# Two-pass graph convolution over 25,000 nodes with final row lookups

A Trainium2 kernel in raw Bass, and a series of changes to it. Each change is traced through the code, then its result is given.

The 250,000 edges are handled in 5 chunks of 50 batches, each batch holding 8 columns of 125 edges. In a sort batch the vector engine builds one-hots and reads ranks from `rank_ps`, the scalar engine scales `prt_onehot` rows into `piece`, and the tensor engine adds each column into `place_ps`. The general-purpose engine then gathers source rows from a table. For each of 61 visit batches per chunk the tensor engine multiplies gathered tiles by target one-hots into `visit_ps`, and the vector engine adds the products into `acc`; this is done in two passes with scaling and table writes between them. Counting semaphores order the engines, several of them starting from a credit that stands for free ring slots.

## The inputs

The reference program's inputs, by name, type and shape:

~~~text
r_input: int32 [512, 200]
L0_rec_input_timestamp: int32 [64, 200]
L0_rec_input_id: int32 [64]
L0_rec_edge_index: int32 [2, 250000]
L0_rec_emb: float32 [25000, 64]
L0_rec_W1: float32 [64, 128]
L0_rec_b1: float32 [128]
L0_rec_W2: float32 [128, 64]
L0_rec_b2: float32 [64]
~~~

## The kernel

This version passes the check below. Parts that the changes do not touch are left out, as marked.

~~~python
from contextlib import ExitStack
import concourse.bass as bass
from concourse import mybir
F32 = mybir.dt.float32
BF16 = mybir.dt.bfloat16
F16 = mybir.dt.float16
I32 = mybir.dt.int32
ALU = mybir.AluOpType
ACT = mybir.ActivationFunctionType
AX = mybir.AxisListType
P = 128
NODES, FEAT, HID, EDGES = 25000, 64, 128, 250000
LOOKUPS = 512 * 200
NT = -(-NODES // P)
BT = 2
NB = NT // BT
BN = BT * P
ET = 4
EN = ET * P
VP = 4
RW = 512
EP = 125
EC = EDGES // EP
CHUNKS = 5
W8 = 8
CB = EC // CHUNKS // W8
GB = -(-(EC // CHUNKS * EP) // (P * W8))
GT = GB * W8
CV = -(-(-(-(EC // CHUNKS * EP) // P) + NB - 1) // W8) * W8
VB = CV // W8
LAG = (W8 - 1 + NB - 1) // W8
RINGB = 16
RINGT = RINGB * W8
RECIPROCAL = (1 << 18) // RINGT + 1
SLOTS = NB * W8
RANKS = SLOTS // 2
CODE = 4096
HALF = CODE // 2
STEPS = 4
LOOPED = 11
OUT_TILES = LOOKUPS // P
OUT_GROUP = 20
OUT_GROUPS = OUT_TILES // OUT_GROUP
OUT_SLOTS = 8
GROUPS = NT // ET
CREDIT = 8
VISIT_CREDIT = 2 * W8
ADD_CREDIT = 2 * W8
TRING = 4
RING = 2 * W8
LATE_ADDS = (4, 5, 6, 7)
BEHIND = W8 + len(LATE_ADDS)
TURN = 2
AHEAD = 6
ON_ACT = (2, 5, 7)
ON_DVE = W8 - len(ON_ACT)
LOW = 2 * P
HIGH = NT // 2
HROW = LOW + 1 + W8
HISTW = W8 * (HROW + 1)
BY_SIGN = 3
BY_ONEHOT = W8 - BY_SIGN
SHARE = 4
NOWHERE = 600.0
MARK = 1 << 16
assert NT % ET == 0 and CV <= RW and CB * W8 * CHUNKS == EC and CB + TURN < VB and GROUPS % 2 and (VB - GROUPS) % 2 == 0 and CHUNKS * VB % 2 and NB == HIGH and BN == LOW
assert OUT_GROUPS * OUT_GROUP == OUT_TILES and OUT_SLOTS * OUT_GROUP <= NT
assert P * NT * RW < CODE * CODE and VB <= GB + LAG and GB == CB - 1 and RANKS <= 512 and W8 % SHARE == 0
assert all(t * RECIPROCAL >> 18 == t // RINGT for t in range(CHUNKS * GT)) and CHUNKS * GT * RECIPROCAL < 1 << 23
assert 3 * EC <= HISTW + CHUNKS * SLOTS <= RINGT * FEAT - SLOTS and RINGT <= P and CHUNKS * GB * P < 1 << 15
assert CV * P < MARK and MARK // P % RW == 0
assert CB % 2 == 0 and GROUPS == CB - 1 and LOOPED * STEPS + 4 == CB - 2
def dve_rank(k):
    return k - sum(m < k for m in ON_ACT)
def build(nc, r_input, edge_index, embT, W1T, b1, W2, b2, out):
    with ExitStack() as ctx:
        def sb(name, shape, dt):
            return ctx.enter_context(nc.sbuf_tensor(name, shape, dt))
        def sem(name):
            return ctx.enter_context(nc.semaphore(name))
        table = [nc.dram_tensor(f"table{r}", [P * NT, FEAT], F32).ap() for r in range(2)]
        lookup = nc.dram_tensor("lookup", [P * NT + P, FEAT], F32).ap()
        visits_dram = nc.dram_tensor("visits_dram", [2, CHUNKS, P * VP], I32).ap()
        acc = sb("acc", [P, NT, FEAT], F32)
        RINGW = RINGT * FEAT
# ... lines 86 to 114 left out
        DW = max(CV, CHUNKS * NB)
# ... lines 116 to 163 left out
        ps = ctx.enter_context(nc.psum_tensor("ps", [P, 8, 512], F32))
# ... lines 165 to 177 left out
        ask_loaded = sem("ask_loaded")
        emb_loaded = [sem(f"emb_loaded{k}") for k in range(2)]
        ints_made = sem("ints_made")
        triangles_made = sem("triangles_made")
# ... lines 182 to 184 left out
        w12_copied = sem("w12_copied")
        emb_multiplied = sem("emb_multiplied")
        emb_scaled = sem("emb_scaled")
        edge_step = sem("edge_step")
        edge_cast = sem("edge_cast")
        hist_onehots = sem("hist_onehots")
        rows_cleared = sem("rows_cleared")
        counters_set = sem("counters_set")
        sign_rows = sem("sign_rows")
        sign_copied = sem("sign_copied")
        group_step = sem("group_step")
        turned_degrees = sem("turned_degrees")
        counts_spread = sem("counts_spread")
        block_counts = sem("block_counts")
        counts_summed = sem("counts_summed")
        hist_added = sem("hist_added")
        chunk_counted = sem("chunk_counted")
        counts_copied = sem("counts_copied")
        deg_copied = sem("deg_copied")
# ... lines 204 to 227 left out
        distances = sem("distances")
        gathered = [sem(f"gathered_{which}") for which in ("even", "odd", "last")]
        landed_of = [sem(f"landed_of_{r}") for r in range(2)]
        waits_passed = sem("waits_passed")
# ... lines 232 to 234 left out
        first_written = sem("first_written")
        second_written = sem("second_written")
        ask_step = sem("ask_step")
        lookup_scaled = sem("lookup_scaled")
        lookup_written = sem("lookup_written")
        rows_fetched = [sem(f"rows_fetched{h}") for h in range(OUT_SLOTS)]
        out_written = [sem(f"out_written{h}") for h in range(OUT_SLOTS)]
        BATCHES = CHUNKS * VB
        GATHERS = CHUNKS * GB
        RANK = 5
        DEC = 9
        table_v = [t.rearrange("(p i) f -> p i f", p=P) for t in table]
        lookup_v = lookup[0:P * NT, :].rearrange("(p i) f -> p i f", p=P)
        ALONE = (CHUNKS - 1) * VB
        TILE_BATCH = 16 * W8
        PER_CHUNK = GB // 2
        def landed(r, c, b):
            if b == GB - 1:
                return gathered[2], TILE_BATCH * (r * CHUNKS + c + 1)
            return gathered[b % 2], TILE_BATCH * ((r * CHUNKS + c) * PER_CHUNK + b // 2 + 1)
        block = ctx.enter_context(nc.Block())
        @block.sync
        def _(sp):
# ... lines 258 to 261 left out
            sp.dma_start(b1_sb[:, :], b1.rearrange("(p a) -> p a", a=1)).then_inc(weights_loaded, 16)
            sp.dma_start(b2_rep[:, :], b2.rearrange("(a f) -> a f", a=1).broadcast_to([P, FEAT])).then_inc(weights_loaded, 16)
            for b in range(2):
                sp.dma_start(emb_sb[:, b, :], embT[:, b * EN:(b + 1) * EN]).then_inc(emb_loaded[b], 16)
            sp.dma_start(rows[0:EP, :], ei[0]).then_inc(rows_loaded, 16)
            def write_first():
                for s in range(GROUPS):
                    if s + 2 < GROUPS:
                        sp.wait_ge(emb_multiplied, s + 1)
                        sp.dma_start(emb_sb[:, s % 2, :], embT[:, (s + 2) * EN:(s + 3) * EN]).then_inc(emb_loaded[s % 2], 16)
                    sp.wait_ge(emb_scaled, s + 3)
                    sp.dma_start(table_v[0][:, s * ET:(s + 1) * ET, :], acc[:, s * ET:(s + 1) * ET, :]).then_inc(first_written, 16)
            sp.wait_ge(base_step, BASE_STEPS)
            for a in range(2):
# ... lines 276 to 279 left out
            def count_landings(r):
                for c in range(CHUNKS):
                    for b in range(GB):
                        sp.wait_ge(*landed(r, c, b))
                        sp.sem_inc(landed_of[r], P)
            write_first()
            count_landings(0)
            sp.wait_ge(pieces_ready, PIECE_CREDIT + CHUNKS * CB * 2 * W8)
            sp.dma_start(ask_i, r_input.rearrange("(p t) -> p t", p=P)).then_inc(ask_loaded, 16)
            count_landings(1)
# ... lines 290 to 297 left out
        def _(pool):
            pool.iota(ramp_i[:, :], pattern=[[1, RW]], base=0, channel_multiplier=0).then_inc(ints_made, 1)
            pool.memset(ones_f, 1.0).then_inc(ints_made, 1)
            pool.memset(zeros_f[:, :], 0.0).then_inc(ints_made, 1)
            pool.memset(zeros[:, :], 0.0).then_inc(ints_made, 1)
            pool.memset(ones[:, :], 1.0).then_inc(ints_made, 1)
            pool.memset(one_col[:, :], 1.0).then_inc(ints_made, 1)
# ... lines 305 to 320 left out
                def gather(place, t, batch):
                    pool.indirect_dma_start(
                        out=place, out_offset=None, in_=table[r],
                        in_offset=bass.IndirectOffsetOnAxis(ap=source[:, t:t + 1], axis=0)).then_inc(batch, 16)
# ... lines 325 to 353 left out
        def _(act):
            def twice(place, digits):
                return act.copy(place[0:EP, :].rearrange("p (e r) -> p e r", r=2),
                                digits[0:EP, :].unsqueeze(2).broadcast_to([EP, EC, 2]))
            act.wait_ge(ints_made, 10)
            act.copy(ramp[:, :], ramp_i[:, :]).then_inc(ramps_cast, 1)
            act.copy(visit_no[:, :], visit_no_i[:, :]).then_inc(ramps_cast, 1)
            act.wait_ge(edge_step, 1)
# ... lines 362 to 366 left out
            act.wait_ge(w12_done, 1)
            act.copy(w12[:, :], w_ps[0:FEAT, 0:FEAT]).then_inc(w12_copied, 1)
            act.copy(c_rep[:, :], w_ps[:, FEAT:2 * FEAT]).then_inc(w12_copied, 1)
            act.wait_ge(counters_set, 2)
            act.wait_ge(edge_step, HALF_STEP)
# ... lines 372 to 389 left out
            def scale_column(s, j, b):
                act.wait_ge(columns_placed, s * W8 + (j + 1))
                for k in range(2):
                    act.activation(piece[0:EP, k, j, :], prt_onehot[0:EP, b, j, :], ACT.Copy,
                                   scale=digit[k][0:EP, bass.ds(s * W8 + j, 1)]).then_inc(pieces_ready, 1)
            def act_onehot(g, k, odd):
                n = g * len(ON_ACT) + ON_ACT.index(k)
                act.wait_ge(act_onehots, n + 1)
                act.activation(distance[:, 0:BN], ramp[:, 0:BN], ACT.Abs, bias=target[:, bass.ds(g * W8 + k, 1)], scale=-1.0).then_inc(distances, 1)
                act.wait_ge(distances, n + 1)
                act.wait_ge(visits_multiplied, g * W8 + (k + 1 + VISIT_CREDIT - RING))
                act.activation(target_onehot[:, odd * W8 + k, :], distance[:, 0:BN], ACT.Relu, bias=one_col[:, 0:1],
                               scale=-1.0).then_inc(act_onehots, 1)
            def sort_batch(i, k):
                s, b = i * STEPS + k, k % 2
                act.wait_ge(rank_step, s * RANK + RANK)
                for j in range(W8):
                    scale_column(s, j, b)
            for s in range(STEPS):
                sort_batch(0, s)
            with act.Fori(1, LOOPED + 1) as i:
                for k in range(STEPS):
                    sort_batch(i, k)
            for s in range((LOOPED + 1) * STEPS, CB):
                sort_batch(*divmod(s, STEPS))
            def columns(s, b, between=None, odd=0):
                act.wait_ge(rank_step, s * RANK + RANK)
                for j in range(W8):
                    scale_column(s, j, b)
                    if between is not None and j in (2, 5):
                        act_onehot(between, ON_ACT[1 + j // 5], odd)
            def visit_batch(g, odd):
                for k in ON_ACT:
                    act_onehot(g, k, odd)
            def both(s, b, g, odd):
                act_onehot(g, ON_ACT[0], odd)
                columns(s, b, between=g, odd=odd)
            for s in range(CB, CB + AHEAD):
                columns(s, s % 2)
            for c in range(CHUNKS):
                g, s = c * VB, (c + 1) * CB + AHEAD
                act.wait_ge(decode_step, c * DEC + DEC)
                if c == CHUNKS - 1:
                    break
                at = CB - AHEAD
                with act.Fori(0, at // 2) as i:
                    for b in range(2):
                        both(s + i * 2 + b, b, g + i * 2 + b, (g + b) % 2)
# ... lines 438 to 443 left out
            def scale_block(r, n, by, step):
                act.load([ended_at], ends[0:1, bass.ds(n, 1)])
                act.reg_alu(end, ended_at, CODE - 1, ALU.bitwise_and)
                if r == 1:
                    act.reg_alu(end, end, BATCHES * W8, ALU.add)
                act.wait_ge(visits_added, end)
                act.wait_ge(constant_added, n * BT + (r * NT + BT))
                for k in range(BT):
                    tile = acc[:, bass.ds(n * BT + k, 1), :].rearrange("p a f -> p (a f)")
                    act.activation(tile, tile, ACT.Copy, scale=by[:, bass.ds(n * BT + k, 1)]).then_inc(step, 1)
            def store_pair(table, n, step, written):
                act.wait_ge(step, n * ET + ET)
                act.dma_start(table[:, bass.ds(n * ET, ET), :], acc[:, bass.ds(n * ET, ET), :]).then_inc(written, 16)
            for r, by, step, to, written in ((0, dtmp, scaled, table_v[1], second_written),
                                             (1, dinv, lookup_scaled, lookup_v, lookup_written)):
# ... lines 459 to 466 left out
            act.dma_start(lookup[P * NT:P * NT + P, :].rearrange("(a i) f -> a i f", a=1),
                          acc[lp:lp + 1, lt:lt + 1, :].broadcast_to([1, P, FEAT])).then_inc(lookup_written, 16)
        @block.tensor
        def _(pe):
            def clear(bank_ap):
                return pe.matmul(bank_ap, zeros[:, 0:P], zeros[:, 0:bank_ap.shape[1]], start=True, stop=False,
                                 skip_group_check=True)
            def add(dst, lhsT, rhs):
                return pe.matmul(dst, lhsT, rhs, start=False, stop=False, skip_group_check=True)
# ... lines 476 to 481 left out
            pe.matmul(w_ps[0:FEAT, 0:FEAT], w1_sb[:, :], w2_sb[:, :], start=True, stop=True)
            pe.matmul(w_ps[:, FEAT:2 * FEAT], b1_rep[:, :], w2_sb[:, :], start=True, stop=True).then_inc(w12_done, 1)
            pe.wait_ge(w12_copied, 2)
            pe.wait_ge(triangles_made, 5)
            pe.matmul(onehot_ps, zeros[:, 0:HIGH], ramp[:, 0:HROW], start=True, stop=False, skip_group_check=True)
            pe.matmul(sign_ps, zeros[:, 0:HIGH], ramp[:, 0:HROW], start=True, stop=False, skip_group_check=True)
            for c in range(CHUNKS):
                if c > 0:
                    pe.wait_ge(counts_copied, 2 * c)
                with pe.Fori(0, CB // 2) as i:
                    for b in range(2):
                        pe.wait_ge(hist_onehots, i * 4 + (c * (2 * CB) + 2 * b + 2))
                        for j in range(W8):
                            if j == BY_ONEHOT:
                                pe.wait_ge(sign_rows, i * (2 * BY_SIGN) + (c * (BY_SIGN * CB) + BY_SIGN * (b + 1)))
                            last = add(onehot_ps if j < BY_ONEHOT else sign_ps, hi_onehot[0:EP, b, j, 0:HIGH],
                                       lo_rows[0:EP, b, j, 0:HROW])
                        last.then_inc(hist_added, 1)
            pe.wait_ge(group_step, 2)
            for h in range(2):
                last = pe.matmul(deg_ps[:, h * HIGH:(h + 1) * HIGH], by_group[:, h * P:(h + 1) * P], identity[0:HIGH, 0:HIGH],
                                 start=True, stop=True)
            last.then_inc(turned_degrees, 1)
            for c in range(CHUNKS):
                pe.wait_ge(counts_spread, c + 1)
# ... lines 507 to 510 left out
                for h in range(2):
                    last = pe.matmul(count_ps[c % 2][:, h, :], ones_f[0:HIGH, :], seed[0:HIGH, c, h * RANKS:(h + 1) * RANKS],
                                     start=True, stop=True)
                last.then_inc(block_counts, 1)
            clear(rank_ps[:, 0, :])
            clear(rank_ps[:, 1, :]).then_inc(rank_zeroed, 1)
            halves = blk_onehot[:, :, :].rearrange("p (h j) n -> p h (j n)", h=2)
            def rank_before(s):
                pe.wait_ge(blk_onehots, s + 1)
                for h in range(2):
                    last = add(rank_ps[:, h, :], before[0:EP, :], halves[0:EP, h, :])
                last.then_inc(rank_summed, 1)
            def rank_rest(s):
                pe.wait_ge(rank_step, s * RANK + 1)
                for counted_by in (after, itself):
                    for h in range(2):
                        last = add(rank_ps[:, h, :], counted_by[0:EP, :], halves[0:EP, h, :])
                last.then_inc(rank_advanced, 1)
            def place_column(s, j):
                pe.wait_ge(pieces_ready, s * (2 * W8) + (2 * j + 2 + PIECE_CREDIT))
                pe.wait_ge(tcol_onehots, s * W8 + (j + 1))
                for k in range(2):
                    last = add(place_ps[k], piece[0:EP, k, j, :], tcol_onehot[0:EP, j % TRING, :])
                last.then_inc(columns_placed, 1)
            place_of = [pe.alloc_register(f"place_of_{k}") for k in range(W8)]
            needed = pe.alloc_register("needed")
            def load_places(r, g):
                pe.load(place_of, visits[1:2, bass.ds((g - r * BATCHES) * W8, W8)])
                pe.reg_alu(needed, place_of[W8 - 1], (1 << 15) - P, ALU.bitwise_and)
                pe.reg_alu(place_of[W8 - 1], place_of[W8 - 1], P - 1, ALU.bitwise_and)
            def wait_landed(r):
                pe.wait_ge(landed_of[r], needed)
            def multiply_visit(r, g, k, odd, alone=False):
                if alone:
                    pe.wait_ge(target_onehots, g * W8 + (k + 2 - ALONE * len(ON_ACT)))
                elif k in ON_ACT:
                    pe.wait_ge(act_onehots, g * len(ON_ACT) + (ON_ACT.index(k) + 2))
                else:
                    pe.wait_ge(target_onehots, g * ON_DVE + (dve_rank(k) + 2))
                if k % SHARE == 0:
                    pe.wait_ge(visits_added, g * W8 + (k + SHARE + ADD_CREDIT - RING))
                place = pe.snap(place_of[k], min_val=0, max_val=RINGT - 1)
                row = gath[:, bass.ds(place, 1), :].rearrange("p a f -> p (a f)")
                for n in range(BT):
                    last = pe.matmul(visit_ps[odd * W8 + k][:, n * FEAT:(n + 1) * FEAT], target_onehot[:, odd * W8 + k, n * P:(n + 1) * P], row,
                                     start=True, stop=True)
                last.then_inc(visits_multiplied, 1)
            def plain_batch(r, g, odd, alone=False):
                load_places(r, g)
                wait_landed(r)
                for k in range(W8):
                    multiply_visit(r, g, k, odd, alone)
            def turn_sources(c):
                pe.wait_ge(decode_step, c * DEC + DEC)
                pe.wait_ge(sources_ready, c + 1)
                for k in range(VP):
                    last = pe.matmul(turned_ps[:, k * P:(k + 1) * P], visit_source.rearrange("p (i k) -> p k i", k=VP)[:, k, :],
                                     identity[:, :], start=True, stop=True)
                last.then_inc(turned_made, 1)
            def pick_tiles(c):
                pe.wait_ge(turned_copied, c + 1)
                pe.wait_ge(visit_tiles, c * VP + VP)
                for k in range(VP):
                    last = pe.matmul(tiles_ps, turned[0:CV // VP, k * P:(k + 1) * P], visit_tile[0:CV // VP, k, :],
                                     start=(k == 0), stop=(k == VP - 1))
                last.then_inc(tiles_made, 1)
            def open_chunk(c):
                if c > 0:
                    pe.wait_ge(sources_ready, c + 1)
                for k in range(2):
                    clear(place_ps[k])
            pe.wait_ge(rank_seeded, 2)
            open_chunk(0)
            rank_before(0)
            rank_rest(0)
            def sort_batch(i, b):
                s = i * 2 + b
                rank_before(s + 1)
                place_column(s, 0)
                place_column(s, 1)
                rank_rest(s + 1)
                for j in range(2, W8):
                    place_column(s, j)
                    if j >= 2 + ET:
                        continue
                    if j == 2:
                        pe.wait_ge(emb_loaded[b], i * 16 + 16)
                        pe.wait_ge(emb_scaled, s + 1)
                    k = j - 2
                    last = pe.matmul(emb_ps[b][:, k * FEAT:(k + 1) * FEAT], emb_sb[:, b, k * P:(k + 1) * P], w12[:, :],
                                     start=True, stop=True)
                    if k == ET - 1:
                        last.then_inc(emb_multiplied, 1)
            def place_batch(s):
                rank_before(s + 1)
                for j in range(W8):
                    place_column(s, j)
                    if j == 1:
                        rank_rest(s + 1)
            def both(s, g, odd, more=True):
                load_places(0, g)
                if more:
                    rank_before(s + 1)
                wait_landed(0)
                for k in range(W8):
                    multiply_visit(0, g, k, odd)
                    place_column(s, k)
                    if more and k == 2:
                        rank_rest(s + 1)
            with pe.Fori(0, CB // 2 - 1) as i:
                for b in range(2):
                    sort_batch(i, b)
# ... lines 623 to 632 left out
            for c in range(CHUNKS - 1):
# ... lines 634 to 642 left out
                turn_sources(c + 1)
                for b in range(at, VB):
                    if c + 2 < CHUNKS and b == at + TURN:
                        open_chunk(c + 2)
                    if c + 2 < CHUNKS and at + TURN <= b < CB + TURN:
                        both(s + b - TURN, g + b, (g + b) % 2)
                    else:
                        plain_batch(0, g + b, (g + b) % 2)
                    if b == at:
                        pick_tiles(c + 1)
            def visit_chunk(r, c):
                g = (r * CHUNKS + c) * VB
                with pe.Fori(0, VB // 2) as i:
                    for b in range(2):
                        plain_batch(r, g + i * 2 + b, (g + b) % 2, alone=True)
                if VB % 2:
                    plain_batch(r, g + VB - 1, (g + VB - 1) % 2, alone=True)
            visit_chunk(0, CHUNKS - 1)
            for c in range(CHUNKS):
                visit_chunk(1, c)
        @block.vector
        def _(dve):
            dve.sem_inc(emb_scaled, 2)
            dve.sem_inc(pieces_ready, PIECE_CREDIT)
            dve.sem_inc(target_onehots, 1)
            dve.sem_inc(act_onehots, 1)
            dve.sem_inc(visits_added, ADD_CREDIT)
            dve.sem_inc(sources_ready, 1)
            def chain(step, first=0):
                n = [first]
                def link(ins):
                    n[0] += 1
                    ins.then_inc(step, 1)
                    dve.wait_ge(step, n[0])
                return link
            E = slice(0, EP)
# ... lines 679 to 695 left out
            step(dve.tensor_scalar(digit[1][E, :], digit[1][E, :], -float(HALF), None, ALU.add))
            def rows_equal(place, width, of_row, digits):
                pairs = [EP, digits.shape[1], width // 2, 2]
                return dve.tensor_tensor(place.rearrange("p j (w r) -> p j w r", r=2),
                                         of_row.rearrange("p (w r) -> p w r", r=2).unsqueeze(1).broadcast_to(pairs),
                                         digits.unsqueeze(2).broadcast_to(pairs), ALU.is_equal)
            dve.wait_ge(ramps_cast, 2)
            for b in range(2):
                dve.memset(lo_rows[:, b, :, :], 0.0).then_inc(rows_cleared, 1)
                dve.wait_ge(rows_cleared, b + 1)
                dve.tensor_tensor(lo_rows[:, b, :, LOW + 1:HROW], ramp[:, 0:W8].unsqueeze(1).broadcast_to([P, W8, W8]),
                                  ramp[:, 0:W8].unsqueeze(2).broadcast_to([P, W8, W8]), ALU.is_equal).then_inc(counters_set, 1)
            dve.tensor_scalar(identity[:, :], ramp[:, 0:P], float(VP), visit_no[:, 0:1], ALU.mult,
                              ALU.is_equal).then_inc(identity_made, 1)
# ... lines 710 to 747 left out
            def constant_tiles(r, row, n, done):
                dve.wait_ge(visits_added, done)
                for k in range(ET):
                    tile = acc[:, bass.ds(n * ET + k, 1), :].rearrange("p a f -> p (a f)")
                    dve.scalar_tensor_tensor(tile, row[:, :], deg[:, bass.ds(n * ET + k, 1)], tile, ALU.mult,
                                             ALU.add).then_inc(constant_added, 1)
                dve.wait_ge(constant_added, n * ET + (r * NT + ET))
            flat = tot.rearrange("p c n -> p (c n)")
            flat_i = tot_i.rearrange("p c n -> p (c n)")
# ... lines 757 to 812 left out
            def seed_ranks(c):
                dve.wait_ge(rank_advanced, c * CB + 1)
                for h in range(2):
                    half = slice(h * W8 // 2, (h + 1) * W8 // 2)
                    dve.scalar_tensor_tensor(rank_ps[:, h, :].rearrange("p (j n) -> p j n", n=NB),
                                             shift[:, c, :].unsqueeze(1).broadcast_to([P, W8 // 2, NB]), float(P),
                                             seed[:, c, :].rearrange("p (n j) -> p j n", j=W8)[:, half, :],
                                             ALU.mult, ALU.add).then_inc(rank_seeded, 1)
            def block_onehots(s):
                dve.wait_ge(rank_advanced, s + 1)
                rows_equal(blk_onehot[E, :, :], NB, ramp[E, 0:NB],
                           edge_hi[E, bass.ds(s * (2 * W8), 2 * W8)].rearrange("p (j r) -> p j r", r=2)).then_inc(blk_onehots, 1)
            def least_ranks(s):
                dve.wait_ge(rank_summed, s + 1)
                with nc.allow_low_precision(reason="a whole number"):
                    dve.tensor_reduce(place_i[E, 0, :].rearrange("p (h j) -> p h j", h=2),
                                      rank_ps[E, :, :].rearrange("p h (j n) -> p h j n", n=NB), AX.X,
                                      ALU.min).then_inc(rank_step, 1)
            def cut_places(s, b):
                dve.wait_ge(rank_step, s * RANK + 1)
                dve.tensor_scalar(place_i[E, 1, :], place_i[E, 0, :], P - 1, None, ALU.bitwise_and).then_inc(rank_step, 1)
                dve.tensor_scalar(tcol[E, b, :], place_i[E, 0, :], 7, RW - 1, ALU.logical_shift_right,
                                  ALU.bitwise_and).then_inc(rank_step, 1)
            def cast_places(s):
                dve.wait_ge(rank_step, s * RANK + 2)
                dve.tensor_copy(prt16[E, :, :], place_i[E, 1, :].unsqueeze(2).broadcast_to([EP, W8, 2])).then_inc(rank_step, 1)
            def partition_onehots(s, b):
                dve.wait_ge(rank_step, s * RANK + 4)
                dve.wait_ge(pieces_ready, s * (2 * W8) + (PIECE_CREDIT - 2 * W8))
                rows_equal(prt_onehot[E, b, :, :], P, ramp[E, 0:P], prt16[E, :, :]).then_inc(rank_step, 1)
            def column_onehot(s, j, b):
                dve.wait_ge(columns_placed, s * W8 + (j + 1 + CREDIT - TRING))
                dve.tensor_scalar(tcol_onehot[E, j % TRING, :], ramp[E, 0:CV], tcol[E, b, j:j + 1], None,
                                  ALU.is_equal).then_inc(tcol_onehots, 1)
            def load_blocks(r, g):
                dve.load(block_of, visits[0:1, bass.ds((g - r * BATCHES) * W8, W8)])
            def target_onehot_of(r, g, k, odd, alone=False):
                if not alone and k in ON_ACT:
                    return
                dve.wait_ge(visits_multiplied, g * W8 + (k + 1 + VISIT_CREDIT - RING))
                dve.tensor_scalar(target_onehot[:, odd * W8 + k, :], ramp[:, 0:BN], target[:, bass.ds((g - r * BATCHES) * W8 + k, 1)], None,
                                  ALU.is_equal).then_inc(target_onehots, 1)
            def add_visit(g, k, odd):
                if k % SHARE == 0:
                    dve.wait_ge(visits_multiplied, g * W8 + (k + SHARE + VISIT_CREDIT))
                dve.wait_ge(visits_added, g * W8 + (k + ADD_CREDIT))
                blk = dve.snap(block_of[k], min_val=0, max_val=NB - 1)
                dst = acc[:, bass.ds(blk * BT, BT), :]
                dve.tensor_tensor(dst, dst, visit_ps[odd * W8 + k].rearrange("p (n f) -> p n f", f=FEAT),
                                  ALU.add).then_inc(visits_added, 1)
            def visit_batch(r, g, odd, late=True, add=True, alone=True):
                for k in range(W8):
                    target_onehot_of(r, g, k, odd, alone)
                    if k < len(LATE_ADDS):
                        if late:
                            add_visit(g - 2, LATE_ADDS[k], odd)
                    elif add:
                        if k == len(LATE_ADDS):
                            load_blocks(r, g - 1)
                        add_visit(g - 1, k - len(LATE_ADDS), 1 - odd)
            def last_adds(r, g, odd):
                for k in LATE_ADDS:
                    add_visit(g - 1, k, 1 - odd)
                load_blocks(r, g)
                for k in range(W8):
                    add_visit(g, k, odd)
# ... lines 879 to 881 left out
                def link(ins):
                    n[0] += 1
                    ins.then_inc(decode_step, 1)
                    if n[0] < DEC:
                        dve.wait_ge(decode_step, c * DEC + n[0])
# ... lines 887 to 895 left out
            def spread_tiles(c):
                for k in range(VP):
                    dve.tensor_scalar(visit_tile[0:CV // VP, k, :], ramp[0:CV // VP, 0:GT], tile_of_flat[0:CV // VP, c * VP + k:c * VP + k + 1],
                                      None, ALU.is_equal).then_inc(visit_tiles, 1)
            def copy_turned(c):
                dve.wait_ge(turned_made, c + 1)
                dve.tensor_copy(turned[0:CV // VP, :], turned_ps).then_inc(turned_copied, 1)
            def copy_tiles(c):
                dve.wait_ge(tiles_made, c + 1)
                dve.tensor_copy(source[:, c * GT:(c + 1) * GT], tiles_ps).then_inc(sources_ready, 1)
            tile_of_flat = tile_of[:, :, :].rearrange("p c k -> p (c k)")
            dve.wait_ge(rank_zeroed, 1)
            dve.wait_ge(ramps_cast, 2)
            seed_ranks(0)
            def first_places(s):
                block_onehots(s)
                least_ranks(s)
                cut_places(s, 0)
                cast_places(s)
                partition_onehots(s, 0)
            first_places(0)
            def sort_batch(i, k, emb=True):
                s, b = i * STEPS + k, k % 2
                block_onehots(s + 1)
                if emb:
                    dve.wait_ge(emb_multiplied, s)
                    dve.tensor_tensor(acc[:, bass.ds((s - 1) * ET, ET), :], emb_ps[1 - b].rearrange("p (t f) -> p t f", f=FEAT),
                                      dinv[:, bass.ds((s - 1) * ET, ET)].unsqueeze(2).broadcast_to([P, ET, FEAT]),
                                      ALU.mult).then_inc(emb_scaled, 1)
                column_onehot(s, 0, b)
                column_onehot(s, 1, b)
                least_ranks(s + 1)
                column_onehot(s, 2, b)
                cut_places(s + 1, 1 - b)
                column_onehot(s, 3, b)
                cast_places(s + 1)
                partition_onehots(s + 1, 1 - b)
                for j in range(4, W8):
                    column_onehot(s, j, b)
            for s in range(STEPS):
                sort_batch(0, s, emb=s > 0)
            with dve.Fori(1, LOOPED + 1) as i:
                for k in range(STEPS):
                    sort_batch(i, k)
            sort_batch(*divmod(CB - 2, STEPS))
            seed_ranks(1)
            sort_batch(*divmod(CB - 1, STEPS))
# ... lines 943 to 946 left out
            for s in range(CB, CB + AHEAD):
                sort_batch(*divmod(s, STEPS), emb=False)
            dve.wait_ge(visits_loaded, 16)
            def both(s, b, g, odd, late=True, add=True, last=False):
                for step in BOTH:
# ... lines 952 to 962 left out
                    elif what == "load":
                        if add:
                            load_blocks(0, g - 1)
                    elif last:
                        continue
                    elif what == "blocks":
                        block_onehots(s + 1)
                    elif what == "least":
                        least_ranks(s + 1)
                    elif what == "cut":
                        cut_places(s + 1, 1 - b)
                    elif what == "cast":
                        cast_places(s + 1)
                    elif what == "partitions":
                        partition_onehots(s + 1, 1 - b)
            for c in range(CHUNKS - 1):
                g, s = c * VB, (c + 1) * CB + AHEAD
                at = CB - AHEAD
                dve.wait_ge(decode_step, c * DEC + DEC)
                for b in range(2):
                    both(s + b, b, g + b, (g + b) % 2, late=g + b > 1, add=g + b > 0)
                with dve.Fori(1, at // 2 - 1) as i:
                    for b in range(2):
                        both(s + i * 2 + b, b, g + i * 2 + b, (g + b) % 2)
                both(s + at - 2, 0, g + at - 2, g % 2)
                if c + 2 < CHUNKS:
                    seed_ranks(c + 2)
                both(s + at - 1, 1, g + at - 1, (g + 1) % 2, last=c + 2 == CHUNKS)
                decode(c + 1)
                spread_tiles(c + 1)
                copy_turned(c + 1)
                for b in range(at, VB):
                    if c + 2 < CHUNKS and at + TURN <= b < CB + TURN:
                        both(s + b - TURN, b % 2, g + b, (g + b) % 2)
# ... lines 997 to 1001 left out
            def constant_batches(r, row, g):
                first = g * W8 + (W8 - BEHIND + ADD_CREDIT)
                with dve.Fori(0, GROUPS // 2) as i:
                    for b in range(2):
                        visit_batch(r, i * 2 + (g + b), (g + b) % 2)
                        constant_tiles(r, row, i * 2 + b, i * (2 * W8) + (first + b * W8))
                visit_batch(r, g + GROUPS - 1, (g + GROUPS - 1) % 2)
                constant_tiles(r, row, GROUPS - 1, first + (GROUPS - 1) * W8)
            def plain_batches(r, g, count):
                with dve.Fori(0, count // 2) as i:
                    for b in range(2):
                        visit_batch(r, i * 2 + (g + b), (g + b) % 2)
            constant_batches(0, c_rep, ALONE)
            plain_batches(0, ALONE + GROUPS, VB - GROUPS)
            last_adds(0, BATCHES - 1, (BATCHES - 1) % 2)
            dve.wait_ge(visits_added, BATCHES * W8 + ADD_CREDIT)
            find_asked()
            dve.wait_ge(second_written, 16 * GROUPS)
            for b in range(2):
                visit_batch(1, BATCHES + b, (BATCHES + b) % 2, late=False, add=b > 0)
            constant_batches(1, b2_rep, BATCHES + 2)
            plain_batches(1, BATCHES + 2 + GROUPS, BATCHES - 2 - GROUPS)
            last_adds(1, 2 * BATCHES - 1, (2 * BATCHES - 1) % 2)
            dve.wait_ge(visits_added, 2 * BATCHES * W8 + ADD_CREDIT)
BOTH = [("blocks",), ("target", 0), ("column", 0), ("late add", 4), ("target", 1), ("late add", 5), ("column", 1),
        ("target", 3), ("least",), ("late add", 6), ("column", 2), ("cut",), ("late add", 7), ("column", 3), ("load",),
        ("target", 4), ("add", 0), ("cast",), ("column", 4), ("target", 6), ("add", 1), ("partitions",), ("column", 5),
        ("add", 2), ("column", 6), ("add", 3), ("column", 7)]
PIECE_CREDIT = 2 * 2 * W8
BASE_STEPS = CHUNKS + 6 + CHUNKS + 2 + 3 + 4 + 1 + (CHUNKS - 1) + 3 + 2 + 6
ASK_STEPS = 9
HALF_STEP = 4
def kernel(**inputs):
    import numpy as np
    import concourse.bacc as bacc
    from concourse.bass_utils import run_bass_kernel_spmd
    emb = np.asarray(inputs["L0_rec_emb"])
    embT = np.zeros((FEAT, NT * P), emb.dtype)
    embT[:, 0:NODES] = emb.T
    arrays = {
# ... lines 1042 to 1050 left out
    args = [nc.dram_tensor(name, a.shape, mybir.dt.from_np(a.dtype), kind="ExternalInput").ap() for name, a in arrays.items()]
    args.append(nc.dram_tensor("out", [LOOKUPS, FEAT], F32, kind="ExternalOutput").ap())
# ... lines 1053 to 1056 left out
~~~

## The check

Each version is built for the chip and then run in the instruction-level simulator with its race detector on. The run must end, and the outputs must be finite and agree with the reference within bounds. A version can fail by a data race (a PSUM bank conflict among them), a semaphore race, a deadlock, NaN or inf, wrong values, a read of memory that it has not written, or a refusal by the build. The simulator fills memory that was never written with NaN and refuses most reads of bytes that still belong to an earlier tile.

## Change 1, to the kernel above

~~~diff
--- before.py
+++ after.py
@@ -241,7 +241,7 @@
         out_written = [sem(f"out_written{h}") for h in range(OUT_SLOTS)]
         BATCHES = CHUNKS * VB
         GATHERS = CHUNKS * GB
-        RANK = 5
+        RANK = 6
         DEC = 9
         table_v = [t.rearrange("(p i) f -> p i f", p=P) for t in table]
         lookup_v = lookup[0:P * NT, :].rearrange("(p i) f -> p i f", p=P)
@@ -402,8 +402,9 @@
                                scale=-1.0).then_inc(act_onehots, 1)
             def sort_batch(i, k):
                 s, b = i * STEPS + k, k % 2
-                act.wait_ge(rank_step, s * RANK + RANK)
                 for j in range(W8):
+                    if j % (W8 // 2) == 0:
+                        act.wait_ge(rank_step, s * RANK + (RANK - 1 + j // (W8 // 2)))
                     scale_column(s, j, b)
             for s in range(STEPS):
                 sort_batch(0, s)
@@ -413,8 +414,9 @@
             for s in range((LOOPED + 1) * STEPS, CB):
                 sort_batch(*divmod(s, STEPS))
             def columns(s, b, between=None, odd=0):
-                act.wait_ge(rank_step, s * RANK + RANK)
                 for j in range(W8):
+                    if j % (W8 // 2) == 0:
+                        act.wait_ge(rank_step, s * RANK + (RANK - 1 + j // (W8 // 2)))
                     scale_column(s, j, b)
                     if between is not None and j in (2, 5):
                         act_onehot(between, ON_ACT[1 + j // 5], odd)
@@ -836,10 +838,12 @@
             def cast_places(s):
                 dve.wait_ge(rank_step, s * RANK + 2)
                 dve.tensor_copy(prt16[E, :, :], place_i[E, 1, :].unsqueeze(2).broadcast_to([EP, W8, 2])).then_inc(rank_step, 1)
-            def partition_onehots(s, b):
-                dve.wait_ge(rank_step, s * RANK + 4)
-                dve.wait_ge(pieces_ready, s * (2 * W8) + (PIECE_CREDIT - 2 * W8))
-                rows_equal(prt_onehot[E, b, :, :], P, ramp[E, 0:P], prt16[E, :, :]).then_inc(rank_step, 1)
+            def partition_onehots(s, b, h):
+                half = slice(h * W8 // 2, (h + 1) * W8 // 2)
+                if h == 0:
+                    dve.wait_ge(rank_step, s * RANK + 4)
+                    dve.wait_ge(pieces_ready, s * (2 * W8) + (PIECE_CREDIT - 2 * W8))
+                rows_equal(prt_onehot[E, b, half, :], P, ramp[E, 0:P], prt16[E, half, :]).then_inc(rank_step, 1)
             def column_onehot(s, j, b):
                 dve.wait_ge(columns_placed, s * W8 + (j + 1 + CREDIT - TRING))
                 dve.tensor_scalar(tcol_onehot[E, j % TRING, :], ramp[E, 0:CV], tcol[E, b, j:j + 1], None,
@@ -912,7 +916,8 @@
                 least_ranks(s)
                 cut_places(s, 0)
                 cast_places(s)
-                partition_onehots(s, 0)
+                for h in range(2):
+                    partition_onehots(s, 0, h)
             first_places(0)
             def sort_batch(i, k, emb=True):
                 s, b = i * STEPS + k, k % 2
@@ -929,8 +934,10 @@
                 cut_places(s + 1, 1 - b)
                 column_onehot(s, 3, b)
                 cast_places(s + 1)
-                partition_onehots(s + 1, 1 - b)
-                for j in range(4, W8):
+                partition_onehots(s + 1, 1 - b, 0)
+                column_onehot(s, 4, b)
+                partition_onehots(s + 1, 1 - b, 1)
+                for j in range(5, W8):
                     column_onehot(s, j, b)
             for s in range(STEPS):
                 sort_batch(0, s, emb=s > 0)
@@ -974,7 +981,7 @@
                     elif what == "cast":
                         cast_places(s + 1)
                     elif what == "partitions":
-                        partition_onehots(s + 1, 1 - b)
+                        partition_onehots(s + 1, 1 - b, k)
             for c in range(CHUNKS - 1):
                 g, s = c * VB, (c + 1) * CB + AHEAD
                 at = CB - AHEAD
@@ -1025,7 +1032,7 @@
             dve.wait_ge(visits_added, 2 * BATCHES * W8 + ADD_CREDIT)
 BOTH = [("blocks",), ("target", 0), ("column", 0), ("late add", 4), ("target", 1), ("late add", 5), ("column", 1),
         ("target", 3), ("least",), ("late add", 6), ("column", 2), ("cut",), ("late add", 7), ("column", 3), ("load",),
-        ("target", 4), ("add", 0), ("cast",), ("column", 4), ("target", 6), ("add", 1), ("partitions",), ("column", 5),
+        ("target", 4), ("add", 0), ("cast",), ("column", 4), ("target", 6), ("add", 1), ("partitions", 0), ("column", 5), ("partitions", 1),
         ("add", 2), ("column", 6), ("add", 3), ("column", 7)]
 PIECE_CREDIT = 2 * 2 * W8
 BASE_STEPS = CHUNKS + 6 + CHUNKS + 2 + 3 + 4 + 1 + (CHUNKS - 1) + 3 + 2 + 6
~~~

`partition_onehots` is split into two half-width instructions, `RANK` becomes 6, and the scalar engine waits on `rank_step` separately for each half of the columns. Two things are to be checked: whether `rank_step` values `s * RANK + 5` and `s * RANK + 6` each follow the half of `prt_onehot` that `scale_column` then reads, and whether every other `rank_step` wait still names its intended step with six increments.

Per batch `least_ranks` adds one to `rank_step`, `cut_places` two, `cast_places` one and each half of `partition_onehots` one. Half 0 writes rows 0 to 3 and brings 6s + 5; half 1 writes rows 4 to 7 and brings 6s + 6. The scalar waits evaluate to 6s + 5 before column 0 and 6s + 6 before column 4, each behind the half then read. For reuse of slot `b`, half 0 waits for `pieces_ready` at 16s + 16; less `PIECE_CREDIT` = 32 that is every piece of batches 0 to s - 2. Half 1 follows that wait on the same queue.

The waits at `s * RANK + 1`, `+ 2` and `+ 4` name `least_ranks`, the first cut and `cast_places`, all among the first four increments, whose order is kept. `first_places`, the vector `sort_batch` and `BOTH` each issue both halves, so batch s starts at 6s everywhere. The `column_onehot` between the halves raises `tcol_onehots`, not `rank_step`, and needs placements of batch s only, whose `prt_onehot` rows were finished in the preceding vector batch or in `first_places(0)`.

Verdict: it passes the check.

Result: the version passed the check.

## Change 2, on top of change 1

This one passes the check and is taken as given; some later changes start from it.

~~~diff
--- before.py
+++ after.py
@@ -47,6 +47,9 @@
 VISIT_CREDIT = 2 * W8
 ADD_CREDIT = 2 * W8
 TRING = 4
+BUSY = 16
+BUSY_LAST = 40
+LAST = 9
 RING = 2 * W8
 LATE_ADDS = (4, 5, 6, 7)
 BEHIND = W8 + len(LATE_ADDS)
@@ -557,8 +560,12 @@
                     last = pe.matmul(visit_ps[odd * W8 + k][:, n * FEAT:(n + 1) * FEAT], target_onehot[:, odd * W8 + k, n * P:(n + 1) * P], row,
                                      start=True, stop=True)
                 last.then_inc(visits_multiplied, 1)
-            def plain_batch(r, g, odd, alone=False):
+            def keep_busy(count):
+                for k in range(count):
+                    add(ps[:, 0, :], zeros[:, 0:P], zeros[:, :])
+            def plain_batch(r, g, odd, alone=False, busy=0):
                 load_places(r, g)
+                keep_busy(busy)
                 wait_landed(r)
                 for k in range(W8):
                     multiply_visit(r, g, k, odd, alone)
@@ -590,19 +597,15 @@
                 rank_before(s + 1)
                 place_column(s, 0)
                 place_column(s, 1)
+                pe.wait_ge(emb_loaded[b], i * 16 + 16)
+                pe.wait_ge(emb_scaled, s + 1)
+                for k in range(ET):
+                    last = pe.matmul(emb_ps[b][:, k * FEAT:(k + 1) * FEAT], emb_sb[:, b, k * P:(k + 1) * P], w12[:, :],
+                                     start=True, stop=True)
+                last.then_inc(emb_multiplied, 1)
                 rank_rest(s + 1)
                 for j in range(2, W8):
                     place_column(s, j)
-                    if j >= 2 + ET:
-                        continue
-                    if j == 2:
-                        pe.wait_ge(emb_loaded[b], i * 16 + 16)
-                        pe.wait_ge(emb_scaled, s + 1)
-                    k = j - 2
-                    last = pe.matmul(emb_ps[b][:, k * FEAT:(k + 1) * FEAT], emb_sb[:, b, k * P:(k + 1) * P], w12[:, :],
-                                     start=True, stop=True)
-                    if k == ET - 1:
-                        last.then_inc(emb_multiplied, 1)
             def place_batch(s):
                 rank_before(s + 1)
                 for j in range(W8):
@@ -654,11 +657,13 @@
                         pick_tiles(c + 1)
             def visit_chunk(r, c):
                 g = (r * CHUNKS + c) * VB
-                with pe.Fori(0, VB // 2) as i:
+                looped = VB // 2 if c < CHUNKS - 1 else (VB - LAST) // 2
+                with pe.Fori(0, looped) as i:
                     for b in range(2):
                         plain_batch(r, g + i * 2 + b, (g + b) % 2, alone=True)
-                if VB % 2:
-                    plain_batch(r, g + VB - 1, (g + VB - 1) % 2, alone=True)
+                for b in range(2 * looped, VB):
+                    busy = 0 if c < CHUNKS - 1 or b == VB - 1 else BUSY_LAST if b == VB - 2 else BUSY
+                    plain_batch(r, g + b, (g + b) % 2, alone=True, busy=busy)
             visit_chunk(0, CHUNKS - 1)
             for c in range(CHUNKS):
                 visit_chunk(1, c)
~~~

## Change 3, to the kernel above

~~~diff
--- before.py
+++ after.py
@@ -413,8 +413,9 @@
             for s in range((LOOPED + 1) * STEPS, CB):
                 sort_batch(*divmod(s, STEPS))
             def columns(s, b, between=None, odd=0):
-                act.wait_ge(rank_step, s * RANK + RANK)
                 for j in range(W8):
+                    if j % (W8 // 2) == 0:
+                        act.wait_ge(rank_step, s * RANK + (RANK - 1 + j // (W8 // 2)))
                     scale_column(s, j, b)
                     if between is not None and j in (2, 5):
                         act_onehot(between, ON_ACT[1 + j // 5], odd)
~~~

In `columns`, the single `rank_step` wait is replaced by one before column 0 at `s * RANK + RANK - 1` and one before column 4 at `s * RANK + RANK`. Two things are to be checked: whether `rank_step` at `s * RANK + 4` follows the `partition_onehots` write that `scale_column` reads for columns 0 to 3, and whether the second wait orders columns 4 to 7 after their `prt_onehot` write.

With `RANK` at 5, `least_ranks` adds one to `rank_step`, `cut_places` two, `cast_places` one and `partition_onehots` one. The first new wait is 5s + 4, the count that `cast_places(s)` brings. `partition_onehots(s, b)` starts behind `dve.wait_ge(rank_step, s * RANK + 4)`, the same count, and adds the fifth only when its write is done. One value therefore releases both the vector write of all eight rows and the scalar reads of columns 0 to 3.

The second wait is 5s + 5, the write's own increment, so columns 4 to 7 are ordered behind it. It does nothing for the four columns already read.

The first call of `columns` has s = `CB` = 50 and slot 0. At 254, `scale_column(50, 0, 0)` may read `prt_onehot`, which still holds batch 48. On the other side the write waits for `pieces_ready` at 50 * 16 + 16; less the credit of 32 that is 784 pieces, batches 0 to 48. No line orders batch 50's write against batch 50's read, which is a race on `prt_onehot` on a chip as well.

Verdict: it fails with a data race.

Result: the version failed with a data race.

~~~text
RaceCondition: Single-core race (core 0)
WRITE(prt_onehot) without proper synchronization with prior op READ(prt_onehot) which is Activation instruction #1575, but this WRITE is only synchronized with Activation instructions through #1558.
Prior Instruction I-18592 : ACT Activation wait:S[columns_placed]>=401 out=[dt.float16@late_set+1952:[[12192, 125], [1, 128]]] in=[dt.float16@prt_onehot_set:[[2048, 125], [1, 128]], 0, dt.float32@scratch_set+8592:[[14192, 125], [1, 1]], 0] func=ActivationFunctionType.Copy  update:S[pieces_ready]++1
Current Instruction I-35724 : DVE TensorTensor wait:S[pieces_ready]>=816 out=[dt.float16@prt_onehot_set:[[2048, 125], [1, 1024]]] in=[dt.float16@ramp_set:[[512, 125], [0, 8], [1, 128]], dt.float16@prt16_set:[[16, 125], [2, 8], [0, 64], [1, 2]]] op=AluOpType.is_equal  update:S[rank_step]++1
~~~

## Change 4, on top of change 2

~~~diff
--- before.py
+++ after.py
@@ -597,15 +597,19 @@
                 rank_before(s + 1)
                 place_column(s, 0)
                 place_column(s, 1)
-                pe.wait_ge(emb_loaded[b], i * 16 + 16)
-                pe.wait_ge(emb_scaled, s + 1)
-                for k in range(ET):
-                    last = pe.matmul(emb_ps[b][:, k * FEAT:(k + 1) * FEAT], emb_sb[:, b, k * P:(k + 1) * P], w12[:, :],
-                                     start=True, stop=True)
-                last.then_inc(emb_multiplied, 1)
                 rank_rest(s + 1)
                 for j in range(2, W8):
                     place_column(s, j)
+                    if j >= 2 + ET:
+                        continue
+                    if j == 2:
+                        pe.wait_ge(emb_loaded[b], i * 16 + 16)
+                        pe.wait_ge(emb_scaled, s + 1)
+                    k = j - 2
+                    last = pe.matmul(emb_ps[b][:, k * FEAT:(k + 1) * FEAT], emb_sb[:, b, k * P:(k + 1) * P], w12[:, :],
+                                     start=True, stop=True)
+                    if k == ET - 1:
+                        last.then_inc(emb_multiplied, 1)
             def place_batch(s):
                 rank_before(s + 1)
                 for j in range(W8):
~~~

The four `emb_ps` matmuls move from a run before `rank_rest(s + 1)` to one after each of `place_column(s, 2)` through `place_column(s, 5)`, with their waits at `j == 2`. Two things are to be checked: whether `start=True` into `emb_ps` between `place_column` calls leaves the sums in `place_ps` intact, and whether `emb_multiplied` rises once per batch, after the last `emb_ps` matmul, without a circular wait.

`place_column` adds with `start=False` into `place_ps[k]`, `CV` = 488 columns wide, and `emb_ps[b]` takes `ET` * `FEAT` = 256. A 512-column bank has 24 columns left beside a `place_ps` sum, so the two lie in different banks. The Trainium skill's PSUM page limits the clearing of a first matmul to written-bits in its own output's bank, and data stay. The bits under `place_ps` survive each of the four calls, and earlier `emb_ps` outputs, each a single start-and-stop matmul, keep their values.

In the loop j = 2 to 5 gives k = 0 to 3, and only k = `ET` - 1 increments, so `emb_multiplied` rises once, behind the fourth matmul. The `emb_scaled` wait for s + 1 is met in vector batch s - 1, because the count starts at 2. The load of group s needs `emb_multiplied` at s - 1 and, earlier on its queue, `emb_scaled` at s, both from earlier batches. The four place calls need `column_onehot` results that vector batch s issues before batch s + 1 waits for `emb_multiplied` at s + 1. No circle forms.

Verdict: it passes the check.

Result: the version passed the check.

## Change 5, on top of change 2

~~~diff
--- before.py
+++ after.py
@@ -405,9 +405,8 @@
                                scale=-1.0).then_inc(act_onehots, 1)
             def sort_batch(i, k):
                 s, b = i * STEPS + k, k % 2
+                act.wait_ge(rank_step, s * RANK + RANK)
                 for j in range(W8):
-                    if j % (W8 // 2) == 0:
-                        act.wait_ge(rank_step, s * RANK + (RANK - 1 + j // (W8 // 2)))
                     scale_column(s, j, b)
             for s in range(STEPS):
                 sort_batch(0, s)
@@ -417,9 +416,8 @@
             for s in range((LOOPED + 1) * STEPS, CB):
                 sort_batch(*divmod(s, STEPS))
             def columns(s, b, between=None, odd=0):
+                act.wait_ge(rank_step, s * RANK + RANK)
                 for j in range(W8):
-                    if j % (W8 // 2) == 0:
-                        act.wait_ge(rank_step, s * RANK + (RANK - 1 + j // (W8 // 2)))
                     scale_column(s, j, b)
                     if between is not None and j in (2, 5):
                         act_onehot(between, ON_ACT[1 + j // 5], odd)
~~~

The scalar engine's `sort_batch` and `columns` wait once for `s * RANK + RANK` on `rank_step` before column 0, while `partition_onehots` stays in two halves. Two things are to be checked: whether that count follows both half writes of `prt_onehot`, and whether the vector engine can reach the second half through the `column_onehot` between the halves without needing `pieces_ready` from the batch that the scalar engine holds back.

With `RANK` at 6, `least_ranks`, the two cuts and `cast_places` give the first four increments of `rank_step`, half 0 of `partition_onehots` the fifth and half 1 the sixth. All come from the vector queue, which the Trainium skill's PSUM page calls strict FIFO, with attached increments firing on completion. A wait for 6s + 6 thus stands behind rows 0 to 3 and rows 4 to 7 of `prt_onehot`.

While the scalar engine holds batch s + 1, the vector engine is in batch s. Half 0 waits for `pieces_ready` at 16(s + 1) + 16; less the credit of 32 that is 16s pieces, batches 0 to s - 1. Between the halves stands column 4 in `sort_batch`, or column 5 in `BOTH`. With `CREDIT` = 8 and `TRING` = 4 these need column 0 or column 1 of batch s placed. Those placements use pieces of batch s, released by `rank_step` at 6s + 6, which the preceding vector batch or `first_places(0)` supplied. On the tensor queue they follow `rank_before(s + 1)` and, in `both`, visits 0 and 1, whose `block_onehots(s + 1)` and targets 0 and 1 stand earlier in vector batch s. No wait before half 1 asks for a piece of batch s + 1, so the scalar engine is always released.

Verdict: it passes the check.

Result: the version passed the check.

## Change 6, on top of change 1

~~~diff
--- before.py
+++ after.py
@@ -402,9 +402,8 @@
                                scale=-1.0).then_inc(act_onehots, 1)
             def sort_batch(i, k):
                 s, b = i * STEPS + k, k % 2
+                act.wait_ge(rank_step, s * RANK + RANK)
                 for j in range(W8):
-                    if j % (W8 // 2) == 0:
-                        act.wait_ge(rank_step, s * RANK + (RANK - 1 + j // (W8 // 2)))
                     scale_column(s, j, b)
             for s in range(STEPS):
                 sort_batch(0, s)
@@ -414,9 +413,8 @@
             for s in range((LOOPED + 1) * STEPS, CB):
                 sort_batch(*divmod(s, STEPS))
             def columns(s, b, between=None, odd=0):
+                act.wait_ge(rank_step, s * RANK + RANK)
                 for j in range(W8):
-                    if j % (W8 // 2) == 0:
-                        act.wait_ge(rank_step, s * RANK + (RANK - 1 + j // (W8 // 2)))
                     scale_column(s, j, b)
                     if between is not None and j in (2, 5):
                         act_onehot(between, ON_ACT[1 + j // 5], odd)
~~~

The two half-batch `rank_step` waits in the scalar engine's `sort_batch` and `columns` become one wait for `s * RANK + RANK` ahead of all eight columns. Two things are to be checked: whether the `column_onehot` between the two `partition_onehots` halves waits only for `columns_placed` counts reachable while the next batch's `scale_column` is held, and whether the sixth `rank_step` increment follows both halves of `prt_onehot`.

`column_onehot(s, j, b)` waits for `columns_placed` at 8s + j + 1 + `CREDIT` - `TRING`. The first `scale_column` needs a count of 1 before anything is placed, so the count starts with a credit, which `CREDIT` in this wait gives as 8. Column 4, between the halves in `sort_batch`, therefore needs 8s + 1 placements, which ends with column 0 of batch s; column 5 in `BOTH` needs 8s + 2. On the tensor queue `place_column(s, 0)` follows `rank_before(s + 1)`, whose `block_onehots(s + 1)` heads vector batch s. In `both` the visits ahead of columns 0 and 1 use targets 0 and 1, listed before the partition entries. The pieces come from scalar batch s, behind `rank_step` at 6s + 6, which vector batch s - 1 or `first_places(0)` supplied. Holding batch s + 1 blocks none of this.

`least_ranks`, `cut_places` and `cast_places` account for four increments, and halves 0 and 1 for the fifth and sixth in queue order. The count 6s + 6 therefore exists only after all eight rows of slot `b` are written, and every `scale_column` of that batch reads finished rows.

Verdict: it passes the check.

Result: the version passed the check.
